# A change to a kernel

A Trainium2 kernel in raw Bass. Each change is traced through the code before it is run; then its result is given, and at the end why.

## The inputs

The reference program's inputs, by name, type and shape:

~~~text
x: float32 [128, 32, 256]
ctx_1024: float32 [128, 257, 256]
L0_xattn_Wq: float32 [256, 256]
L0_xattn_bq: float32 [256]
L0_xattn_Wk: float32 [256, 256]
L0_xattn_bk: float32 [256]
L0_xattn_Wv: float32 [256, 256]
L0_xattn_bv: float32 [256]
L0_attn_Wq: float32 [128, 256]
L0_attn_bq: float32 [128]
L0_attn_Wk: float32 [128, 256]
L0_attn_bk: float32 [128]
L0_attn_Wv: float32 [128, 256]
L0_attn_bv: float32 [128]
L0_attn_Wo: float32 [256, 128]
L0_attn_bo: float32 [256]
L0_ffn_w1: float32 [1024, 256]
L0_ffn_w2: float32 [256, 1024]
L1_xattn_wq: float32 [16, 16, 16]
L1_xattn_bq: float32 [16, 16]
L1_xattn_wk: float32 [16, 16, 16]
L1_xattn_bk: float32 [16, 16]
L1_xattn_wv: float32 [16, 16, 16]
L1_xattn_bv: float32 [16, 16]
L1_xattn_wo: float32 [256, 256]
L1_xattn_bo: float32 [256]
L1_attn_Wq: float32 [256, 256]
L1_attn_bq: float32 [256]
L1_attn_Wk: float32 [256, 256]
L1_attn_bk: float32 [256]
L1_attn_Wv: float32 [256, 256]
L1_attn_bv: float32 [256]
L1_ffn_router_w: float32 [8, 256]
L1_ffn_w1: float32 [8, 256, 1024]
L1_ffn_w2: float32 [8, 1024, 256]
~~~

## The kernel

This version passes the check below. Parts that the changes do not touch are left out, as marked.

~~~python
from contextlib import ExitStack
import numpy as np
import concourse.bass as bass
from concourse import mybir
F32 = mybir.dt.float32
BF16 = mybir.dt.bfloat16
U32 = mybir.dt.uint32
I32 = mybir.dt.int32
ALU = mybir.AluOpType
ACT = mybir.ActivationFunctionType
AX = mybir.AxisListType.X
P = 128
S = 32
# ... lines 14 to 42 left out
    def at(self, r, k):
        return r * self.per + k
# ... lines 45 to 47 left out
    tiles = t_in["x"].shape[0]
# ... lines 49 to 65 left out
        const, at = {}, 0
# ... lines 67 to 101 left out
    def at(self, tile, name):
        return tile * len(self.names) + self.names.index(name) + 1
# ... lines 104 to 118 left out
        self.tiles = tiles
# ... lines 120 to 383 left out
def stack_phase(nc, first, t_in, const, logits, ps, constants, consts_loaded, zero, contexts, w2, w2_in, table, table_in, tab_i, places, places_in, rt,
# ... lines 385 to 422 left out
    ATT = ("cross0", "self0", "self1")
    qT = {n: sb(f"{n}_qT", [P, H, P]) for n in ("cross0", "self0", "query1")}
# ... lines 425 to 427 left out
    masked = {n: small(n, "masked", S) for n in ATT[1:]}
# ... lines 429 to 434 left out
    probT = {n: sb(f"{n}_probT", [P, KT if n == "cross0" else 1, P]) for n in ATT}
# ... lines 436 to 493 left out
        "query1": ["normT", "q"],
        "self1": ["normT", "v", "probs"],
        "router": ["normT"]}.items()}
    dve_s = {n: Steps(sem("vector_" + n), v) for n, v in {
        "cross0": ["max", "inv", "att", "x"],
        "self0": ["masked", "max", "inv", "scaled", "probsT", "x"],
        "ffn_in": QUANT,
        "ffn": QUANT + ["x"],
        "self1_in": ["x"],
        "self1": ["q", "masked", "max", "turned", "probsT", "inv", "x5"],
        "router": ["logits"]}.items()}
    mom_s = {n: Steps(sem("vector_moments_" + n), ["stats", "moments"]) for n in LN_OF}
    norm_s = {n: Steps(sem("vector_norm_" + n), ["norm"]) for n in LN_OF}
    rstd_s = {n: Steps(sem("pool_rstd_" + n), ["var", "rstd"]) for n in LN_OF}
    bias_s = {n: Steps(sem("pool_bias_" + n), ["x_bias"]) for n in ("cross0", "self0", "query1", "self1")}
    blocks_s = Steps(sem("pool_query_blocks"), ["blocks"])
    def unit_sig(name, per=1):
        return sig(name, per * NB)
    s1_ps, m1_ok, e1_ok = unit_sig("x1_scores_in_psum"), unit_sig("x1_row_max", 2), unit_sig("x1_probs", RG)
    t1_ps, t1_ok = unit_sig("x1_probsT_in_psum", 2), unit_sig("x1_probsT_ready", 2)
    r1_ok, lv_ok = unit_sig("x1_row_sum_inverted"), unit_sig("x1_last_key_values")
    v1_ps, o1_ok = unit_sig("x1_values_in_psum"), unit_sig("x1_last_key_added")
    n1_ok, f1_ok = unit_sig("x1_values_scaled"), unit_sig("x1_values_turned")
    entries_in, table_ok, waits_carried = sem("entries_loaded"), sem("table_filled"), sem("table_waits_carried")
    GROUPS, routed = rt.GROUPS, rt.routed
    place, entries = rt.place, rt.entries
    def group_at(s, turn):
        for g, (first, n) in enumerate(GROUPS[:-2]):
            if s - (first + n + ROUTED_BEHIND) == turn:
                return g
    def tiles_scattered(s, early):
        for g, (first, n) in enumerate(GROUPS[:IN_FIRST]):
            places = [(i, False) for i in range(n)]
            if g == IN_FIRST - 1:
                places = [(i // 2, i % 2 == 1) for i in range(n)]
            for i, (turn, first_unit) in enumerate(places):
                if s == first + n + ROUTED_BEHIND + 4 + turn and early == first_unit:
                    yield first + i
    def bank(n):
# ... lines 533 to 539 stand in the diff
    def W_if(eng, t, s, k):
        if 0 <= t < tiles:
            W(eng, s, t, k)
    def W_bank(eng, *before):
        for t, *readers in before:
            if 0 <= t < tiles:
                for s, k in readers:
                    W(eng, s, t, k)
                return
    def unit_before(t, u, d):
        return (t, u - d) if u >= d else (t - 1, u - d + NB)
    def halves(ap):
        return ap[:, 0:H * P].rearrange("p (h t) -> p h t", h=H)
    CLOSING = {"s1_v_scores": 2, "s1_values": 2, "s1_out": 1, "s1_norm_T": 1, "ro_norm_T": 3, "s1_q": 1, "s1_qT": 2, "s1_masked": 2, "s1_turned": 2, "s1_inv": 2, "ro_norm": 3, "s1_x5": 2,
               "s1_x": 1, "s1_moments": 1, "ro_moments": 2, "s1_norm": 1, "s1_v": 2, "s1_probs": 2, "s1_bias": 2, "ro_rstd": 3, "s1_rstd": 1, "ro_logits": 4,
               "save_norm": 3, "save_x": 2}
    def at(t, step, *unit):
        name = step.__name__
        left = CLOSING.get(name, int(name in ("unit_own", "unit_scaled", "unit_turned") and unit[0] >= 2))
        if 0 <= t < tiles - left:
            step(t, *unit)
    SLOTS = range(-AHEAD, tiles + BEHIND)
    def tensor_steps(pe):
        mm = nc.tensor.matmul
        tr = nc.tensor.transpose
        def product(out, pairs):
            for n, (a, b) in enumerate(pairs):
                t = mm(out, a, b, start=n == 0, stop=n == len(pairs) - 1)
            return t
        def product_in_halves(out, pairs):
            for h in range(H):
                t = product(out[:, h * P:(h + 1) * P], [(a, b[:, h * P:(h + 1) * P]) for a, b in pairs])
            return t
        def route_counts(t):
            g = group_at(t, 2)
            if g is not None:
                W_bank(pe, (t + 4, (act_s["cross0"], "probs")), (t - 1, (dve_s["self1"], "x5")), (t - 2, (dve_s["self1"], "x5")))
                count_on_tensor(nc, pe, rt, const, g, bank(B["rw"]), g == IN_FIRST - 1)
            if t == TABLE_AT:
                W_bank(pe, (t + 4, (act_s["cross0"], "probs")), (t - 1, (dve_s["self1"], "x5")), (t - 2, (dve_s["self1"], "x5")))
                table_rows_on_tensor(nc, pe, rt, const, 0, bank(B["rw"]))
        def W_counts(t):
            g = group_at(t, 2)
            if g is not None:
                W(pe, routed, g, "where")
            if t == TABLE_AT:
                pe.wait_ge(rt.tab_ok, 2)
        def s1_out(t):
            W(pe, f1_ok, t, NB)
            product_in_halves(bank(B["s1_out"])[:, 0:D], [(outT[t % 2][:, k, :], x1_W[:, k, :]) for k in range(H)]).then_inc(pe_s["self1_in"].handle, 1)
        def s1_norm_T(t):
            W(pe, norm_s["self1"], t, "norm")
            W_bank(pe, (t + 3, (dve_s["self0"], "x")), (t - 3, (dve_s["router"], "logits")))
            for h in range(H):
                i = tr(bank(B["s1_norm_T"])[:, h * P:(h + 1) * P], xn["self1"][:, h * P:(h + 1) * P], ident[:])
            i.then_inc(pe_s["self1"].handle, 1)
        def s1_q(t):
            W(pe, act_s["self1"], t, "normT")
            for h in range(H):
                i = product(bank(B["s1_q"])[:, h * P:(h + 1) * P], [(a1_A[:, k, h * P:(h + 1) * P], xnT["self1"][:, k, :]) for k in range(H)])
            i.then_inc(pe_s["self1"].handle, 1)
        def s1_v_scores(t):
            W(pe, dve_s["self1"], t, "q")
            W_counts(t)
            W_bank(pe, (t + 3, (act_s["ffn"], "gelu1")), (t + 2, (act_s["query1"], "q")), (t - 1, (dve_s["self1"], "x5")))
            product(bank(B["s1_v_scores"])[:, 0:D], [(xnT["self1"][:, k, :], full["a1_Wv"][:, k, :]) for k in range(H)])
            for k in range(H):
                for b in range(NB):
                    i = mm(bank(B["s1_v_scores"])[b * S:(b + 1) * S, D:D + S], q1T[:, k, b * S:(b + 1) * S], xnT["self1"][:, k, b * S:(b + 1) * S], start=k == 0, stop=k == H - 1)
            i.then_inc(pe_s["self1"].handle, 1)
        def s1_values(t):
            W(pe, dve_s["self1"], t, "probsT")
            mm(bank(B["s1_values"])[:, 0:D], probT["self1"][:, 0, :], val["self1"][:], start=True, stop=True).then_inc(pe_s["self1"].handle, 1)
        def ro_norm_T(t):
            W(pe, norm_s["router"], t, "norm")
            W_bank(pe, (t + 3, (o1_ok, 2)), (t + 2, (o1_ok, 3)), (t - 1, (act_s["router"], "normT")))
            for h in range(H):
                i = tr(bank(B["ro_norm_T"])[:, h * P:(h + 1) * P], xn5[t % 2][:, h * P:(h + 1) * P], ident[:])
            i.then_inc(pe_s["router"].handle, 1)
        def ro_logits(t):
            W(pe, act_s["router"], t, "normT")
            W_bank(pe, (t + 3, (dve_s["self1_in"], "x")), (t + 2, (dve_s["self1"], "q")), (t - 1, (dve_s["router"], "logits")))
            product(bank(B["ro_logits"])[:, 0:EXP], [(xnT["router"][:, k, :], router[:, k, :]) for k in range(H)]).then_inc(pe_s["router"].handle, 1)
        return product, product_in_halves, route_counts, W_counts, s1_out, s1_norm_T, s1_q, s1_v_scores, s1_values, ro_norm_T, ro_logits
    def vector_steps(dve):
# ... lines 625 to 633 left out
        def masked_max(part, t, src, scale, mask):
            v_.scalar_tensor_tensor(masked[part][:], src, scale, mask[:], ALU.mult, ALU.add).then_inc(dve_s[part].handle, 1)
            W(dve, dve_s[part], t, "masked")
            v_.tensor_reduce(nmax[part][:], masked[part][:], AX, ALU.max, negate=True).then_inc(dve_s[part].handle, 1)
# ... lines 638 to 640 left out
        def unit_own(t, u):
# ... lines 642 to 646 left out
            v_.tensor_tensor(own[q][:], bank(B[f"V{u}"])[:, 0:OWN], lastv[q][:], ALU.add).then_inc(o1_ok.handle, 1)
        def unit_turned(t, u):
            W(dve, n1_ok, t, u + 1)
            v_.transpose(outT[t % 2][:, :, u * S:(u + 1) * S], scaled[u % 2][:].rearrange("p (j c) -> p j c", j=H)).then_inc(f1_ok.handle, 1)
        def s1_x(t):
            W(dve, pe_s["self1_in"], t, "out")
            W(dve, bias_s["query1"], t, "x_bias")
            v_.tensor_tensor(x4[:], bank(B["s1_out"])[:, 0:D], xb3[t % 2][:], ALU.add).then_inc(dve_s["self1_in"].handle, 1)
# ... lines 655 to 659 left out
        def s1_qT(t):
            W(dve, pe_s["self1"], t, "q")
            v_.tensor_tensor(q1T[:], halves(bank(B["s1_q"])), a1_c[:].unsqueeze(2).broadcast_to([P, H, P]), ALU.add).then_inc(dve_s["self1"].handle, 1)
        def s1_masked(t):
            W(dve, act_s["self1"], t, "v")
            masked_max("self1", t, bank(B["s1_v_scores"])[:, D:D + S], float(D) ** -0.5, const["band"])
        def in_blocks(ap):
            return ap.rearrange("p (b k) -> p b k", b=NB)
        def s1_turned(t):
# ... lines 669 to 672 left out
        def s1_inv(t):
            inverse_sum("self1", t)
        def s1_x5(t):
# ... lines 676 to 680 left out
            v_.scalar_tensor_tensor(x5[q][:], bank(B["s1_values"])[:, 0:D], rinv["self1"][:], xb["self1"][:], ALU.mult, ALU.add).then_inc(dve_s["self1"].handle, 1)
# ... lines 682 to 684 left out
        def ro_norm(t):
# ... lines 686 to 690 left out
        return moments, normalise, masked_max, inverse_sum, unit_own, unit_turned, s1_x, s1_moments, s1_norm, s1_qT, s1_masked, in_blocks, s1_turned, s1_inv, s1_x5, ro_moments, ro_norm, ro_logits
    def scalar_steps(act):
        A = nc.scalar.activation
        def s1_norm_T(t):
            W(act, pe_s["self1"], t, "normT")
            A(xnT["self1"][:], halves(bank(B["s1_norm_T"])), ACT.Copy).then_inc(act_s["self1"].handle, 1)
        def s1_v(t):
            W(act, pe_s["self1"], t, "v_scores")
            A(val["self1"][:], bank(B["s1_v_scores"])[:, 0:D], ACT.Copy).then_inc(act_s["self1"].handle, 1)
        def s1_probs(t):
            W(act, dve_s["self1"], t, "max")
            A(prob["self1"][:], masked["self1"][:], ACT.Exp, bias=nmax["self1"][:], accum_out=rsum["self1"][:]).then_inc(act_s["self1"].handle, 1)
        def ro_norm_T(t):
            W(act, pe_s["router"], t, "normT")
            A(xnT["router"][:], halves(bank(B["ro_norm_T"])), ACT.Copy).then_inc(act_s["router"].handle, 1)
        return s1_norm_T, s1_v, s1_probs, ro_norm_T
    def gpsimd_steps(pool):
# ... lines 708 to 723 left out
        def unit_scaled(t, u):
# ... lines 725 to 728 left out
            W(pool, o1_ok, t, u + 1)
            tt(scaled[q][:].rearrange("p (r d) -> p r d", r=RG), own[q][:].rearrange("p (r d) -> p r d", r=RG),
               rinv1[q][:].unsqueeze(2).broadcast_to([P, RG, DH]), ALU.mult).then_inc(n1_ok.handle, 1)
        return inverse_std, plus_bias, s1_rstd, s1_bias, ro_rstd, unit_scaled
    def sync_steps(sp):
# ... lines 734 to 739 left out
        def load_w2(t):
            W(sp, o1_ok, t, NB)
# ... lines 742 to 748 left out
    with nc.Block() as block:
        @block.sync
        def _(sp):
# ... lines 752 to 771 left out
            def next_batch(t, b):
                if t + RING < tiles:
                    W(sp, o1_ok, t, b + 1)
# ... lines 775 to 825 left out
        def _(pe):
# ... lines 827 to 866 left out
            product, product_in_halves, route_counts, W_counts, s1_out, s1_norm_T, s1_q, s1_v_scores, s1_values, ro_norm_T, ro_logits = tensor_steps(pe)
            def c0_norm_T(t):
                W(pe, norm_s["cross0"], t, "norm")
                W_bank(pe, (t - 4, (o1_ok, 3)), (t - 2, (act_s["ffn"], "gelu0")), (t - 1, (act_s["cross0"], "q")))
                for h in range(H):
                    i = tr(bank(B["c0_norm_T"])[:, h * P:(h + 1) * P], xn["cross0"][:, h * P:(h + 1) * P], ident[:])
                i.then_inc(pe_s["cross0"].handle, 1)
            def c0_q(t):
# ... lines 875 to 877 left out
                for h in range(H):
                    i = product(bank(B["c0_q"])[:, h * P:(h + 1) * P], [(x0_A[:, k, h * P:(h + 1) * P], xnT["cross0"][:, k, :]) for k in range(H)])
                i.then_inc(pe_s["cross0"].handle, 1)
            def c0_scores(t):
# ... lines 882 to 885 left out
                W_counts(t - 5)
                W_bank(pe, (t - 5, (dve_s["self1"], "x5")), (t - 2, (act_s["ffn"], "gelu1")), (t - 1, (act_s["cross0"], "probs")))
                pe.wait_ge(c_in[m], (t - m) // RING * C_IN + C_FIRST)
                for k in range(H):
                    for b in range(NB):
                        i = mm(bank(B["c0_scores"])[b * S:(b + 1) * S, 0:KEYS], qT["cross0"][:, k, b * S:(b + 1) * S], cT[m][:, b, k, :], start=k == 0, stop=k == H - 1)
                i.then_inc(pe_s["cross0"].handle, 1)
                if t == 0:
                    setup_scales()
            def c0_probs_T(t):
                if t == 0:
                    keep_busy(1)
                W(pe, act_s["cross0"], t, "probs")
                W_bank(pe, (t - 3, (o1_ok, 1)), (t - 1, (dve_s["self0"], "masked")))
                for k in range(KT):
                    i = tr(bank(B["c0_probs_T"])[:, k * P:(k + 1) * P], prob["cross0"][:, k * P:(k + 1) * P], ident[:])
                i.then_inc(pe_s["cross0"].handle, 1)
            def c0_values(t):
                if t == 0:
                    keep_busy(1)
                W(pe, act_s["cross0"], t, "probsT")
                for k in range(KT):
                    for b in range(NB):
                        i = mm(bank(B["c0_values"])[b * S:(b + 1) * S, 0:D], probT["cross0"][:, k, b * S:(b + 1) * S], cn[t % RING][:, b, k, :], start=k == 0, stop=k == KT - 1)
                i.then_inc(pe_s["cross0"].handle, 1)
            def c0_att_T(t):
                if t == 0:
                    keep_busy(1)
                W(pe, dve_s["cross0"], t, "att")
                for h in range(H):
                    i = tr(bank(B["c0_att_T"])[:, h * P:(h + 1) * P], att[:, h * P:(h + 1) * P], ident[:])
                i.then_inc(pe_s["cross0"].handle, 1)
            def c0_out(t):
                if t == 0:
                    keep_busy(1)
                W(pe, act_s["cross0"], t, "attT")
                product_in_halves(bank(B["c0_out"])[:, 0:D], [(attT["cross0"][:, k, :], full["x0_Wv"][:, k, :]) for k in range(H)]).then_inc(pe_s["cross0"].handle, 1)
                if t == 0:
# ... lines 924 to 930 stand in the diff
            def s0_qkv(t):
                if t == 0:
                    pe.wait_ge(wload, 16 * NW)
                W(pe, act_s["self0"], t, "normT")
                b = bank(B["s0_qkv"])
                for n, w in enumerate(("a0_Wq_T", "a0_Wk_T")):
                    product(b[:, n * P:(n + 1) * P], [(a0_qkv[w][:, k, :], xnT["self0"][:, k, :]) for k in range(H)])
                product(b[:, 2 * P:3 * P], [(xnT["self0"][:, k, :], a0_qkv["a0_Wv_T"][:, k, :]) for k in range(H)]).then_inc(pe_s["self0"].handle, 1)
            def s0_scores(t):
                W(pe, act_s["self0"], t, "qkv")
                for b in range(NB):
                    i = mm(bank(B["s0_scores"])[b * S:(b + 1) * S, 0:S], qT["self0"][:, 0, b * S:(b + 1) * S], kT[:, 0, b * S:(b + 1) * S], start=True, stop=True)
                i.then_inc(pe_s["self0"].handle, 1)
            def s0_values(t):
                W(pe, dve_s["self0"], t, "probsT")
                W_bank(pe, (t - 6, (dve_s["router"], "logits")), (t - 3, (dve_s["self1_in"], "x")), (t - 1, (dve_s["self0"], "x")))
                mm(bank(B["s0_values"])[:, 0:P], val["self0"][:, 0:HD], probT["self0"][:, 0, :], start=True, stop=True).then_inc(pe_s["self0"].handle, 1)
            def s0_out(t):
                W(pe, act_s["self0"], t, "attT")
                mm(bank(B["s0_out"])[:, 0:D], attT["self0"][:, 0, :], a0_woT[:], start=True, stop=True).then_inc(pe_s["self0"].handle, 1)
            def ff_in_T(t):
                W(pe, dve_s["ffn_in"], t, "quant")
                W_counts(t - 3)
                W_bank(pe, (t - 1, (act_s["query1"], "q")), (t + 1, (act_s["cross0"], "probs")))
                dst = bank(B["ff_in_T"]).bitcast(BF16)
                for h in range(H):
                    i = tr(dst[:, h * P:(h + 1) * P], xq[:, h * P:(h + 1) * P], identb[:])
                i.then_inc(pe_s["ffn_in"].handle, 1)
            def ff_up0(t):
                if t == 0:
                    pe.wait_ge(su_q, SU_Q)
                W(pe, act_s["ffn_in"], t, "inT")
                W_bank(pe, (t - 5, (act_s["router"], "normT")), (t - 2, (o1_ok, 2)), (t - 1, (dve_s["ffn"], "x")), (t + 1, (act_s["cross0"], "q")))
                product(bank(B["ff_up0"]), [(xqT[:, k, :], fw[0][:, k, 0:FF // 2]) for k in range(H)]).then_inc(pe_s["ffn"].handle, 1)
            def ff_up1(t):
                product(bank(B["ff_up1"]), [(xqT[:, k, :], fw[0][:, k, FF // 2:FF]) for k in range(H)]).then_inc(pe_s["ffn"].handle, 1)
            def ff_hidden_T(t):
                W(pe, dve_s["ffn"], t, "quant")
                W_bank(pe, (t + 2, (act_s["cross0"], "q")), (t - 2, (o1_ok, 3)))
# ... lines 970 to 976 left out
            def q1_norm_T(t):
                W(pe, norm_s["query1"], t, "norm")
                W_counts(t - 2)
                W_bank(pe, (t + 2, (act_s["cross0"], "probs")), (t - 3, (dve_s["self1"], "x5")))
                for h in range(H):
                    i = tr(bank(B["q1_norm_T"])[:, h * P:(h + 1) * P], xn["query1"][:, h * P:(h + 1) * P], ident[:])
                i.then_inc(pe_s["query1"].handle, 1)
            def q1_q(t):
                if t == 0:
                    pe.wait_ge(su_cp, SU_CP)
                W(pe, act_s["query1"], t, "normT")
                for h in range(H):
                    i = mm(bank(B["q1_q"])[:, h * P:(h + 1) * P], x1_B[:, h, :], xnT["query1"][:, h, :], start=True, stop=True)
                i.then_inc(pe_s["query1"].handle, 1)
            def unit_scores(t, u):
                if u == 0:
                    W(pe, blocks_s, t, "blocks")
                last = unit_before(t, u, 1)
                W_if(pe, last[0], t1_ok, 2 * last[1] + 2)
                for r in range(RG):
                    for h in range(H):
                        i = mm(ps[h * HS:(h + 1) * HS, r, 0:KEYS], qblk[t % 2][r * GD:(r + 1) * GD, h, u, :, :].rearrange("p e q -> p (e q)"),
                               cT[t % RING][r * GD:(r + 1) * GD, u, h, :], start=True, stop=True)
                i.then_inc(s1_ps.handle, 1)
            def unit_probs_T(t, u, j):
                W(pe, e1_ok, t, RG * u + 2 * j + 2)
                for r in (2 * j, 2 * j + 1):
                    for n in range(KT):
                        i = tr(ps[:, r, n * P:(n + 1) * P], p1[u % 2][:, r, n * P:(n + 1) * P], ident[:])
                i.then_inc(t1_ps.handle, 1)
            def values_of(t, u, b):
                W(pe, t1_ok, t, 2 * u + 2)
                for r in range(RG):
                    for n in range(KT):
                        for head in range(H * HG):
                            lo = head // HG * P + r * GD + head % HG * DH
                            rows_of = slice(head * S, (head + 1) * S)
                            i = mm(b[rows_of, r * DH:(r + 1) * DH], p1T[u % 2][:, r, n, rows_of], cn[t % RING][:, u, n, lo:lo + DH], start=n == 0, stop=n == KT - 1)
# ... lines 1015 to 1027 stand in the diff
                at(s + 1, ff_hidden_T)
                at(s - 4, ro_logits)
                at(s + 2, s0_scores)
                at(s, unit_scores, 2)
                at(s + 3, c0_scores)
                at(s, unit_values, 0)
                at(s + 1, ff_down)
                at(s, unit_probs_T, 2, 0)
                route_counts(s - 1)
                at(s + 3, c0_probs_T)
                at(s + 2, s0_values)
                at(s, unit_probs_T, 2, 1)
                at(s + 2, s0_out)
                at(s, unit_scores, 3)
                at(s + 1, q1_norm_T)
                at(s + 3, c0_values)
                at(s, unit_values, 1)
                at(s + 1, q1_q)
                at(s - 1, s1_norm_T)
                at(s + 3, c0_att_T)
                at(s - 3, ro_norm_T)
                at(s, unit_probs_T, 3, 0)
                at(s, unit_probs_T, 3, 1)
                at(s + 3, c0_out)
                at(s + 2, ff_in_T)
                at(s - 1, s1_q)
                at(s + 2, ff_up0)
# ... lines 1055 to 1071 stand in the diff
        @block.scalar
        def _(act):
            A = nc.scalar.activation
            nc.scalar.dma_start(fw_raw[0].rearrange("p (h f) -> p h f", h=H), t_in["f1"].rearrange("(h p) f -> p h f", p=P)).then_inc(fw_in, 16)
            nc.scalar.dma_start(fw_raw[1].rearrange("p (k d) -> p k d", k=FK), t_in["f2"].rearrange("(k p) d -> p k d", p=P)).then_inc(fw_in, 16)
            for n in COLS:
                nc.scalar.dma_start(cols[n][:], t_in[n]).then_inc(setup_in, 16)
            for n in SETUP[2:]:
                nc.scalar.dma_start(setup_w[n], t_in[n].rearrange("(h p) d -> p h d", p=P)).then_inc(setup_in, 16)
            for n, buf in bd.items():
                nc.scalar.dma_start(buf, t_in[n]).then_inc(setup_in, 16)
            act.wait_ge(su_first, FIRST)
            def c0_norm_T(t):
                W(act, pe_s["cross0"], t, "normT")
                A(xnT["cross0"][:], halves(bank(B["c0_norm_T"])), ACT.Copy).then_inc(act_s["cross0"].handle, 1)
            def c0_q(t):
                W(act, pe_s["cross0"], t, "q")
                for h in range(H):
                    i = A(qT["cross0"][:, h, :], halves(bank(B["c0_q"]))[:, h, :], ACT.Identity, bias=x0_c[:, h:h + 1])
                i.then_inc(act_s["cross0"].handle, 1)
            def c0_probs(t):
                W(act, dve_s["cross0"], t, "max")
                A(prob["cross0"][:], bank(B["c0_scores"])[:, 0:KEYS], ACT.Exp, bias=nmax["cross0"][:], accum_out=rsum["cross0"][:]).then_inc(act_s["cross0"].handle, 1)
            def c0_probs_T(t):
                W(act, pe_s["cross0"], t, "probsT")
                A(probT["cross0"][:], halves(bank(B["c0_probs_T"])), ACT.Copy).then_inc(act_s["cross0"].handle, 1)
            def c0_att_T(t):
                W(act, pe_s["cross0"], t, "attT")
                A(attT["cross0"][:], halves(bank(B["c0_att_T"])), ACT.Copy).then_inc(act_s["cross0"].handle, 1)
            def s0_norm_T(t):
                W(act, pe_s["self0"], t, "normT")
                A(xnT["self0"][:], halves(bank(B["s0_norm_T"])), ACT.Copy).then_inc(act_s["self0"].handle, 1)
            def s0_qkv(t):
                if t == 0:
                    act.wait_ge(wload, 16 * NW)
                W(act, pe_s["self0"], t, "qkv")
                b = bank(B["s0_qkv"])
                A(qT["self0"][:, 0, :], b[:, 0:P], ACT.Identity, bias=a0_col["a0_bq"][:])
                A(kT[:, 0, :], b[:, P:2 * P], ACT.Identity, bias=a0_col["a0_bk"][:])
                A(val["self0"][:, 0:HD], b[:, 2 * P:3 * P], ACT.Copy).then_inc(act_s["self0"].handle, 1)
            def s0_probs(t):
                W(act, dve_s["self0"], t, "max")
                A(prob["self0"][:], masked["self0"][:], ACT.Exp, bias=nmax["self0"][:], accum_out=rsum["self0"][:]).then_inc(act_s["self0"].handle, 1)
# ... lines 1115 to 1120 left out
            def ff_gelu0(t):
                W(act, pe_s["ffn"], t, "up0")
                W(act, dve_s["ffn_in"], t, "dequant")
                A(hid[:, 0:FF // 2], bank(B["ff_up0"]), ACT.Gelu, scale=dq[:, 0:1]).then_inc(act_s["ffn"].handle, 1)
            def ff_gelu1(t):
                W(act, pe_s["ffn"], t, "up1")
                A(hid[:, FF // 2:FF], bank(B["ff_up1"]), ACT.Gelu, scale=dq[:, 0:1]).then_inc(act_s["ffn"].handle, 1)
# ... lines 1128 to 1150 left out
            s1_norm_T, s1_v, s1_probs, ro_norm_T = scalar_steps(act)
# ... lines 1152 to 1158 left out
            def slot(s):
# ... lines 1160 to 1175 left out
                at(s - 2, s1_norm_T)
                at(s - 4, ro_norm_T)
# ... lines 1178 to 1186 left out
                at(s + 3, c0_norm_T)
# ... lines 1188 to 1190 left out
                at(s + 2, s0_norm_T)
                at(s - 2, s1_probs)
                route_exp(s - 2)
                at(s + 3, c0_q)
# ... lines 1195 to 1206 left out
        def _(pool):
# ... lines 1208 to 1214 left out
            inverse_std, plus_bias, s1_rstd, s1_bias, ro_rstd, unit_scaled = gpsimd_steps(pool)
# ... lines 1216 to 1241 left out
                for h in range(H):
                    i = tt(qblk[t % 2][:, h], qT["query1"][:, h, :].rearrange("p (b q) -> p b q", b=NB).unsqueeze(2).broadcast_to([P, NB, HG, S]),
                           const["head_of_dim"][:].unsqueeze(1).unsqueeze(3).broadcast_to([P, NB, HG, S]), ALU.mult)
                i.then_inc(blocks_s.handle, 1)
            def unit_last(t, u):
                last = unit_before(t, u, 2)
                W_if(pool, last[0], o1_ok, last[1] + 1)
                W(pool, e1_ok, t, RG * u + RG)
                tt(lastv[u % 2][:].rearrange("p (r d) -> p r d", r=RG), lastk[t % RING][:, u, :].rearrange("p (r d) -> p r d", r=RG),
                   p1[u % 2][:, :, KEYS - 1:KEYS].broadcast_to([P, RG, DH]), ALU.mult).then_inc(lv_ok.handle, 1)
            pool.sem_inc(waits_carried, 1)
            def write_entry(t, k):
                g = [n for n, (first, _) in enumerate(GROUPS) if first <= t][-1]
                if (t, k) == (0, 0):
                    pool.wait_ge(entries_in, 16)
                    pool.wait_ge(table_ok, 16)
                if t == GROUPS[g][0] and k == 0:
                    W(pool, routed, g, "place")
                    pool.wait_ge(waits_carried, g + 1)
                    tt(rt.waiting[:], const["row"][:], const["row"][:], ALU.add).then_inc(waits_carried, 1)
                    pool.wait_ge(waits_carried, g + 2)
                nc.gpsimd.indirect_dma_start(table, bass.IndirectOffsetOnAxis(ap=place[:, t, k:k + 1], axis=0), entries[:, t, k, :], None).then_inc(table_in, 16)
            def scatter_behind(s, t_values, u_values):
                for t in tiles_scattered(s, u_values == 0):
                    W_if(pool, t_values, v1_ps, u_values + 1)
                    for k in range(TOPK):
                        write_entry(t, k)
            def first_gather(u):
                W(pool, first.from_ok, u, 1)
                pool.wait_ge(waits_carried, IN_FIRST + 1 + u)
                tt(rt.waiting[:], const["row"][:], const["row"][:], ALU.add).then_inc(waits_carried, 1)
                pool.wait_ge(waits_carried, IN_FIRST + 2 + u)
                nc.gpsimd.indirect_dma_start(first.xe[u][:], None, xnorm[0:IN_FIRST * GROUP].rearrange("t p d -> (t p) d"),
                                             bass.IndirectOffsetOnAxis(ap=first.from_ix[u][:], axis=0)).then_inc(first.xe_in[u], 16)
            def slot(s):
                at(s + 1, unit_scaled, 1)
                at(s + 2, q1_blocks)
                at(s + 1, unit_last, 3)
# ... lines 1280 to 1287 stand in the diff
                at(s - 1, ro_rstd)
# ... lines 1289 to 1294 stand in the diff
                scatter_behind(s, s + 2, 0)
                if s == tiles - 3:
                    first_gather(1)
                at(s + 3, q1_rstd)
                at(s + 6, c0_rstd)
                at(s + 4, ff_rstd)
                at(s + 2, unit_last, 2)
            for s in SLOTS:
                slot(s)
        @block.vector
        def _(dve):
            v_ = nc.vector
            dve.wait_ge(su_mm, 1)
            v_.tensor_copy(x0_A[:], ps[:, 0:2, 0:D]).then_inc(su_first, 1)
            v_.tensor_copy(x0_c[:], ps[:, 5, 0:H]).then_inc(su_first, 1)
            dve.wait_ge(first_in, 32)
            v_.tensor_scalar(rows["x0_bv"][:], rows["x0_bv"][:], float(D) ** -0.5, None, ALU.mult).then_inc(su_first, 1)
            v_.tensor_scalar(full["x0_Wv"][:], full["x0_Wv"][:], float(D) ** -0.5, None, ALU.mult).then_inc(su_first, 1)
            def setup_sizes():
                dve.wait_ge(consts_loaded, 16)
                v_.tensor_copy(identb[:], ident[:]).then_inc(su_q, 1)
                dve.wait_ge(fw_in, 32)
                for n in (0, 1):
                    v_.tensor_reduce(fw_abs[:, n:n + 1], fw_raw[n], AX, ALU.add, apply_absolute_value=True).then_inc(su_q, 1)
            def setup_scales():
                dve.wait_ge(su_mm, 2)
                v_.tensor_scalar(fw_scale[:], ps[:, 2, 2 * D - 2:2 * D], 1.0 / (D * FF), EPS, ALU.mult, ALU.max).then_inc(su_q, 1)
                dve.wait_ge(su_q, 4)
                v_.reciprocal(fw_inv[:], fw_scale[:]).then_inc(su_q, 1)
                dve.wait_ge(su_q, 5)
                for n in (0, 1):
                    v_.tensor_scalar(fw_raw[n], fw_raw[n], fw_inv[:, n:n + 1], MAGIC, ALU.mult, ALU.add).then_inc(su_q, 1)
            def setup_rounded():
                dve.wait_ge(su_q, 7)
                for n in (0, 1):
                    v_.tensor_scalar(fw_raw[n], fw_raw[n], MAGIC, 1.0, ALU.subtract, ALU.min).then_inc(su_q, 1)
            def setup_bias_rows():
                dve.wait_ge(setup_in, 16 * NS)
                for h in range(H):
# ... lines 1334 to 1351 left out
            moments, normalise, masked_max, inverse_sum, unit_own, unit_turned, s1_x, s1_moments, s1_norm, s1_qT, s1_masked, in_blocks, s1_turned, s1_inv, s1_x5, ro_moments, ro_norm, ro_logits = vector_steps(dve)
# ... lines 1353 to 1362 left out
                v_.tensor_reduce(nmax["cross0"][:], bank(B["c0_scores"])[:, 0:KEYS], AX, ALU.max, negate=True).then_inc(dve_s["cross0"].handle, 1)
# ... lines 1364 to 1369 left out
                v_.scalar_tensor_tensor(att[:], lastq[t % RING][:], prob["cross0"][:, KEYS - 1:KEYS], bank(B["c0_values"])[:, 0:D], ALU.mult, ALU.add).then_inc(dve_s["cross0"].handle, 1)
# ... lines 1371 to 1465 left out
                            rv.carry(g, *GROUPS[g])
                if (s, j) > (TOTAL_AT, 2) and (s, j) < (TABLE_AT, 2):
                    next(first_table, None)
                if (s, j) == (TABLE_AT, 2):
                    rv.rows(0, bank(B["rw"]), tab_i[0])
            def first_from(u):
                if u == 0:
                    dve.wait_ge(places_in[0], 16)
                column = dve.value_load(tab_i[0][0:1, bass.ds(u + P, 1)], min_val=0, max_val=EXP * tiles)
                v_.tensor_copy(first.from_ix[u][:], places[0][:, column, 0:1]).then_inc(first.from_ok.handle, 1)
            def slot(s):
                at(s, unit_own, 0)
                at(s + 1, ff_x)
                at(s + 1, q1_moments)
                routing(s - 1, 2)
                at(s + 3, c0_inv)
                at(s - 1, s1_norm)
                at(s, unit_turned, 0)
                at(s + 1, q1_norm)
                at(s + 2, s0_x)
                at(s, unit_max, 3, 0)
                at(s + 2, ff_moments)
                at(s, unit_max, 3, 1)
                at(s + 3, c0_att)
                at(s, unit_own, 1)
                at(s + 2, ff_norm)
                routing(s - 1, 3)
                at(s, unit_inverse, 2)
                at(s + 2, ff_quantise_in)
                at(s + 4, c0_norm)
                at(s, unit_inverse, 3)
                at(s + 3, c0_x)
                routing(s - 1, 4)
                at(s + 3, s0_moments)
                at(s + 5, c0_moments)
                at(s, unit_turned, 1)
                at(s - 1, s1_qT)
                at(s + 3, s0_norm)
# ... lines 1504 to 1510 stand in the diff
                if s == tiles - 2:
# ... lines 1512 to 1522 stand in the diff
                at(s + 1, unit_inverse, 0)
                at(s - 1, s1_x5)
                routing(s - 1, 7)
                routing(s, 0)
                at(s, s1_x)
                at(s, s1_moments)
                at(s - 1, ro_moments)
                at(s - 3, ro_logits)
                routing(s, 1)
                at(s + 3, s0_masked)
                at(s + 1, unit_inverse, 1)
                at(s + 1, unit_max, 2, 0)
                at(s + 1, unit_max, 2, 1)
                at(s + 4, c0_max)
                at(s + 3, s0_scaled)
            for s in SLOTS:
                slot(s)
    return sync_steps, tensor_steps, scalar_steps, gpsimd_steps, vector_steps
def expert_phase(nc, first, closing, t_in, const, ps, xnorm, table, table_in, places, places_in, tab_i, rt, w2, w2_in, out, tiles, blocks, cap, sem, sig, sb):
    ident = const["ident"]
    w1 = [first.w1, sb("w1_block1", [P, H, FF])]
    exp_table = sb("exp_table", [P, 1])
    hold = sb("rt_hold", [P, 1])
    gate_of = [sb(f"gate_of{b}", [P, 1]) for b in (0, 1)]
    from_ix, xe, w1_in, xe_in, from_ok = first.from_ix, first.xe, first.w1_in, first.xe_in, first.from_ok
    to_ix = [sb(f"to_ix{b}", [P, 1], U32) for b in (0, 1)]
    xeT = [sb(f"xeT{b}", [P, H, P]) for b in (0, 1)]
    heT = [sb(f"heT{b}", [P, FK, P]) for b in (0, 1)]
    ye = [sb(f"ye{b}", [P, D]) for b in (0, 1)]
    gate_ok = sig("block_gates_staged", 1)
    carried = sem("waits_carried")
    ye_out = [sem(f"block_out{b}") for b in (0, 1)]
    xeT_ps, xeT_ok, up_ps, heT_ok = sig("block_xT_in_psum", 1), sig("block_xT_ready", 1), sig("block_upT_in_psum", 2), sig("block_hiddenT", 2)
    y_ps, ye_ok = sig("block_y_in_psum", 1), sig("block_y", 1)
    LAST = len(rt.GROUPS) - 1
    LATE = tiles - IN_FIRST * GROUP
    first_n = whole_blocks(IN_FIRST * GROUP)
    STARTED = 3
# ... lines 1561 to 1585 left out
    with nc.Block() as block:
        @block.vector
        def _(dve):
# ... lines 1589 to 1591 left out
            moments, normalise, masked_max, inverse_sum, unit_own, unit_turned, s1_x, s1_moments, s1_norm, s1_qT, s1_masked, in_blocks, s1_turned, s1_inv, s1_x5, ro_moments, ro_norm, ro_logits = vector_steps(dve)
# ... lines 1593 to 1605 left out
                if not is_at(u, 0, 1):
                    dve.wait_ge(ye_out[b], (u - b) * 8)
                v_.tensor_copy(to_ix[b][:], places[round_of(u, n)][:, column(u, n), 0:1])
                v_.tensor_scalar(ye[b][:], ps[:, 3, 0:D], gate_of[b][:], None, ALU.mult).then_inc(ye_ok.handle, 1)
            def late_choice(g):
                for step in (rv.best, rv.shifted, rv.first_key, rv.first_top, rv.first_hot, rv.rest, rv.second, rv.second_key,
                             rv.second_rank, rv.second_top, rv.second_hot, rv.run_0, rv.run_1, rv.run_2, rv.run_3):
                    step(g, *rt.GROUPS[g])
            def late_places(g):
                if g == LAST:
                    next(second_table)
                for step in (rv.sum, rv.share, rv.where, rv.second_share, rv.held, rv.kept, rv.both, rv.gate,
                             rv.both_columns, rv.address, rv.address_sum, rv.whole, rv.column, rv.column_f, rv.place):
                    step(g, *rt.GROUPS[g])
                    if step == rv.where and g < LAST:
                        rv.carry(g, *rt.GROUPS[g])
            def rows_copy(u, b):
                W(dve, xeT_ps, u, 1)
                v_.tensor_copy(xeT[b][:].rearrange("p h t -> p (h t)"), ps[:, 2, 0:D]).then_inc(xeT_ok.handle, 1)
            def block_copies(u, b, n=None):
                if reaches(u, 1):
                    rows_copy(u + 1, 1 - b)
                if reaches(u, 3):
                    stage_from(u + 3, 1 - b, n)
                down_copy(u - 1, 1 - b, n)
                if reaches(u, 1):
                    stage_gates(u + 1, 1 - b, n)
                if is_at(u, 3):
                    late_choice(LAST - 1)
                if is_at(u, 5):
                    late_places(LAST - 1)
                if is_at(u, 6):
                    late_choice(LAST)
                if is_at(u, 9):
                    late_places(LAST)
                if is_at(u, 10, 11):
                    for _ in range(10):
                        next(second_table, None)
                if is_at(u, 13):
                    rv.rows(1, late_counts, tab_i[1])
                    dve.wait_ge(rt.tab_ok, 4)
            s1_qT(tiles - 2)
            rows_copy(0, 0)
            unit_own(tiles - 1, 2)
            unit_own(tiles - 1, 3)
            unit_turned(tiles - 1, 2)
            s1_masked(tiles - 2)
            unit_turned(tiles - 1, 3)
            stage_from(2, 0)
            s1_turned(tiles - 2)
            s1_inv(tiles - 2)
            ro_norm(tiles - 3)
            s1_x5(tiles - 2)
            s1_x(tiles - 1)
            s1_moments(tiles - 1)
            ro_moments(tiles - 2)
            ro_logits(tiles - 4)
            rows_copy(1, 1)
            s1_norm(tiles - 1)
            stage_from(3, 1)
            s1_qT(tiles - 1)
            stage_gates(0, 0)
            stage_gates(1, 1)
            s1_masked(tiles - 1)
            s1_turned(tiles - 1)
            s1_inv(tiles - 1)
            ro_norm(tiles - 2)
            s1_x5(tiles - 1)
            ro_moments(tiles - 1)
            ro_logits(tiles - 3)
            ro_norm(tiles - 1)
            ro_logits(tiles - 2)
            rows_copy(2, 0)
            stage_from(4, 0)
            ro_logits(tiles - 1)
            down_copy(0, 0)
            stage_gates(2, 0)
            rows_copy(3, 1)
            stage_from(5, 1)
            down_copy(1, 1)
            stage_gates(3, 1)
            skewed(dve, block_copies)
            down_copy(blocks - 1, (blocks - 1) % 2)
        @block.tensor
        def _(pe):
            mm = nc.tensor.matmul
            product, product_in_halves, route_counts, W_counts, s1_out, s1_norm_T, s1_q, s1_v_scores, s1_values, ro_norm_T, ro_logits = tensor_steps(pe)
# ... lines 1693 to 1742 left out
            s1_v_scores(tiles - 2)
            up(0, 0, 4)
            up(0, 4, 5)
            s1_values(tiles - 2)
            s1_out(tiles - 1)
# ... lines 1748 to 1751 left out
            s1_norm_T(tiles - 1)
            ro_norm_T(tiles - 3)
            s1_q(tiles - 1)
            up(1, 0, 3)
            s1_v_scores(tiles - 1)
            up(1, 3, 7)
            up(1, 7, 8)
            s1_values(tiles - 1)
            ro_logits(tiles - 3)
            ro_norm_T(tiles - 2)
# ... lines 1762 to 1765 left out
            ro_norm_T(tiles - 1)
# ... lines 1767 to 1774 left out
        def _(act):
            A = nc.scalar.activation
            s1_norm_T, s1_v, s1_probs, ro_norm_T = scalar_steps(act)
# ... lines 1778 to 1789 left out
            s1_norm_T(tiles - 1)
            ro_norm_T(tiles - 3)
# ... lines 1792 to 1795 left out
            ro_norm_T(tiles - 2)
            gelu(1, 1, 0)
            gelu(1, 1, 1)
            ro_norm_T(tiles - 1)
# ... lines 1800 to 1803 left out
        def _(pool):
            g = nc.gpsimd
            inverse_std, plus_bias, s1_rstd, s1_bias, ro_rstd, unit_scaled = gpsimd_steps(pool)
# ... lines 1807 to 1852 left out
            unit_scaled(tiles - 1, 2)
            unit_scaled(tiles - 1, 3)
# ... lines 1855 to 1941 left out
    tiles = B // NB
# ... lines 1943 to 1990 left out
~~~

## The check

Each version is built for the chip and then run in the instruction-level simulator with its race detector on. The run must end, and the outputs must be finite and agree with the reference within bounds. A version can fail by a data race, a semaphore race, a deadlock, NaN or inf, wrong values, a read of memory that it has not written, or a refusal by the build. The simulator fills memory that was never written with NaN and refuses most reads of bytes that still belong to an earlier tile. The race detector takes semaphore waits and drains, with what follows from them, as order. Queue order serves between TensorE's matmuls and transposes, except in the row-tile case below; on another engine it does not order a compute instruction's write after an earlier compute instruction's read, whatever the distance. It also counts as data races, when nothing orders them, two engines on one PSUM bank and 32-partition quadrant, reads included; two matmuls from different row tiles of one tiling mode into one bank and quadrant; and two Pool instructions in which different Q7 cores both read or both write the same 16 partitions, the cores being counted from each operand's start partition. A wait on an engine's compute instruction covers its earlier compute instructions. Most reads of SBUF or PSUM bytes last written under another tensor's name are refused, padding included.

## Change 1, to the kernel above

~~~diff
--- before.py
+++ after.py
@@ -533,7 +533,7 @@
         return ps[:, n, :]
     B = {"ff_hidden_T": 6, "ro_logits": 4, "s0_scores": 5, "c0_scores": 7, "V0": 5, "ff_down": 6, "rw": 7, "c0_probs_T": 5, "s0_values":
          4, "s0_out": 4, "q1_norm_T": 7, "c0_values": 5, "V1": 6, "q1_q": 7, "s1_norm_T": 4, "c0_att_T": 5, "ro_norm_T": 6, "c0_out": 5, "ff_in_T": 7,
-         "s1_q": 4, "ff_up0": 6, "ff_up1": 7, "V2": 6, "V3": 5, "s1_v_scores": 7, "c0_norm_T": 6, "s0_norm_T": 5, "c0_q": 6,
+         "s1_q": 4, "ff_up0": 6, "ff_up1": 7, "V2": 6, "V3": 4, "s1_v_scores": 7, "c0_norm_T": 6, "s0_norm_T": 5, "c0_q": 6,
          "s0_qkv": 5, "s1_values": 7, "s1_out": 4}
     def W(eng, s, r, k):
         eng.wait_ge(s.handle, s.at(r, k))
@@ -924,7 +924,6 @@
                     setup_folds()
             def s0_norm_T(t):
                 W(pe, norm_s["self0"], t, "norm")
-                W_bank(pe, (t - 3, (o1_ok, 4)))
                 for h in range(H):
                     i = tr(bank(B["s0_norm_T"])[:, h * P:(h + 1) * P], xn["self0"][:, h * P:(h + 1) * P], ident[:])
                 i.then_inc(pe_s["self0"].handle, 1)
@@ -1015,13 +1014,13 @@
                 i.then_inc(v1_ps.handle, 1)
             def unit_values(t, u):
                 if u == 0:
-                    W_bank(pe, (t + 2, (dve_s["self0"], "masked")), (t - 1, (o1_ok, 4)))
+                    W_bank(pe, (t + 2, (dve_s["self0"], "masked")), (t - 1, (o1_ok, 1)))
                 if u == 1:
                     W_bank(pe, (t + 1, (dve_s["ffn"], "x")), (t - 1, (o1_ok, 3)))
                 if u == 2:
                     W_bank(pe, (t + 2, (act_s["ffn"], "gelu0")), (t - 3, (act_s["router"], "normT")))
                 if u == 3:
-                    W_bank(pe, (t + 3, (dve_s["cross0"], "x")), (t, (o1_ok, 1)))
+                    W_bank(pe, (t - 1, (dve_s["self1"], "q")), (t + 2, (dve_s["self0"], "x")))
                 values_of(t, u, bank(B[f"V{u}"]))
             def slot(s):
                 at(s, unit_probs_T, 1, 1)
@@ -1055,17 +1054,17 @@
                 at(s + 2, ff_up1)
                 at(s + 1, unit_scores, 0)
                 at(s, unit_values, 2)
-                at(s, unit_values, 3)
                 at(s - 1, s1_v_scores)
                 at(s + 4, c0_norm_T)
                 at(s + 1, unit_probs_T, 0, 0)
                 at(s + 3, s0_norm_T)
                 at(s + 1, unit_probs_T, 0, 1)
                 at(s + 4, c0_q)
+                at(s, unit_values, 3)
                 at(s + 1, unit_scores, 1)
                 at(s + 3, s0_qkv)
+                at(s - 1, s1_values)
                 at(s, s1_out)
-                at(s - 1, s1_values)
                 at(s + 1, unit_probs_T, 1, 0)
             for s in SLOTS:
                 slot(s)
@@ -1280,8 +1279,7 @@
                 at(s + 4, s0_rstd)
                 at(s + 4, s0_bias)
                 at(s + 1, unit_scaled, 2)
-                at(s + 1, unit_scaled, 3)
-                scatter_behind(s, s + 1, 3)
+                scatter_behind(s, s + 1, 2)
                 at(s + 2, unit_last, 0)
                 at(s + 2, q1_bias)
                 at(s, s1_bias)
@@ -1289,6 +1287,7 @@
                 if s == tiles - 3:
                     first_gather(0)
                 at(s + 5, c0_bias)
+                at(s + 1, unit_scaled, 3)
                 at(s + 2, unit_last, 1)
                 at(s + 1, s1_rstd)
                 at(s + 2, unit_scaled, 0)
@@ -1504,7 +1503,6 @@
                 at(s + 1, unit_max, 0, 0)
                 at(s + 1, unit_max, 0, 1)
                 at(s, unit_own, 2)
-                at(s, unit_own, 3)
                 at(s + 2, ff_hidden_scale)
                 at(s, unit_turned, 2)
                 at(s - 1, s1_masked)
@@ -1512,11 +1510,12 @@
                     first_from(0)
                     first_from(1)
                 at(s + 2, ff_quantise_hidden)
+                at(s - 1, s1_turned)
+                at(s, unit_own, 3)
                 at(s + 1, unit_max, 1, 0)
-                at(s, unit_turned, 3)
-                at(s - 1, s1_turned)
                 routing(s - 1, 5)
                 at(s + 1, unit_max, 1, 1)
+                at(s, unit_turned, 3)
                 at(s - 1, s1_inv)
                 routing(s - 1, 6)
                 at(s - 2, ro_norm)
~~~

### Trace

1. The hunks in order.
 - Bank map: V3 moves from bank 5 to bank 4.
 - `s0_norm_T` loses its wait on `o1_ok` 4 (bank 5).
 - `unit_values` 0 falls back to `o1_ok` 1. `unit_values` 3 waits for `dve_s["self1"]` "q" of t-1, else `dve_s["self0"]` "x" of t+2.
 - PE slot: V3 moves behind `c0_q`, and `s1_values` goes before `s1_out`.
 - Pool slot: `unit_scaled` 3 moves behind `c0_bias`, and the scatter gates on `v1_ps` 3.
 - Vector slot: `unit_own` 3 moves behind `s1_turned`, and `unit_turned` 3 behind `unit_max` 1,1.

2. Bank 5, PE order in slot s: s0_scores(s+2), V0(s), c0_probs_T(s+3), c0_values, c0_att_T, c0_out, s0_norm_T(s+3), s0_qkv(s+3). Is `s0_norm_T` open without its wait? The last reader before it is `c0_x`. `W(pe, norm_s["self0"], t, "norm")` names a Vector compute instruction queued after `c0_x` of that tile, and a wait on an engine's compute instruction covers its earlier compute instructions. Closed.

3. V0 at t=tiles-2 has t+2=tiles, so it takes (tiles-3, `o1_ok` 1). In slot tiles-3 the tile s+3 does not exist, so V0(tiles-3) was the bank's last user and `unit_own` 0 its reader. Closed. For a middle tile "masked" of t+2 covers s0_scores. c0_probs_T(s+3) waits (t-3, `o1_ok` 1), the read of V0(s).

4. Bank 4 order: ro_logits(s-4), s0_values(s+2), s0_out(s+2), s1_norm_T(s-1), s1_q(s-1), V3(s), s1_out(s). At t=0 there is no s1_q(-1), and the fallback "x" of tile 2 is the reader of s0_out(2). At t=5 "q" of tile 4 is `s1_qT(4)`, the reader of s1_q(4). s1_out(t) waits `f1_ok` NB, and `unit_turned` 3 comes after `unit_own` 3. ro_logits in the next slot waits "x" of that s1_out. No bank conflict.

5. Do middle slots close a cycle? Vector has `s1_qT(s-1)`, own 2, masked, turned(s-1), own 3, max(s+1,1,0), max(1,1), `unit_turned` 3. PE issues s1_v_scores, V3, unit_scores(s+1,1), s1_values, s1_out. Own 3 needs V3, which needs the earlier q. The two maxima need unit_scores(s+1,1), after V3 and before s1_out. No cycle.

6. Pool: `unit_scaled` 3 now stands before `unit_last(s+1,1)`, whose wait is `o1_ok` 4 of tile s. Own 3 needs no Pool result behind that place in the printed lines. `unit_last(s+1,0)` needs `o1_ok` 3, which is own 2. The scaled/own reuse waits are left out. `s1_values` before `s1_out` needs "probsT", from `s1_turned`, which precedes own 3. Its bank 7 readers are covered, since masked waits for "v". Closed.

7. Last trip, t=tiles-1. `unit_values` is absent from CLOSING, so PE issues V3(tiles-1) in the stack phase's `with nc.Block()`, slot tiles-1. It first waits for "q" of tiles-2. Who increments it? CLOSING gives "s1_qT": 2, so the stack block's Vector stream issues it only for t < tiles-2. `s1_qT(tiles-2)` is the first Vector step listed after the helpers in `expert_phase`, inside a second `with nc.Block()`. Its producer s1_q(tiles-2) does run in the first block, because "s1_q" is 1.

8. Could Vector simply run ahead into the second block? The Trainium skill does not say how a Block ends. The printed cut is telling. PE defers s1_v_scores(tiles-2), which needs this q. Pool defers `unit_scaled` 2 and 3 of tiles-1, which need deferred own 2 and 3. Even saves are deferred with their producers. The first block's former V3(tiles-1) waited for (t, `o1_ok` 1), and own 0 is not deferred. V2(tiles-1) waits for router "normT" of tiles-4, also inside. Each printed wait of the first block that was checked is met within it, as a join of the engines between blocks requires. The new wait is the exception found.

9. With that join, PE stands at V3(tiles-1) waiting for a Vector instruction that starts only after PE has left the block. Vector reaches the end and waits for PE. The semaphore never reaches q of tiles-2. This does not depend on timing. Without a join, Vector would issue `s1_qT(tiles-2)` and PE would continue.

10. Weighing: no unordered bank access, illegal operand or unwritten read appears. The one exposed place is the cross-block wait of the last tile's V3, and the consistent split of deferred steps points to a join. The forecast is a hang at the end of the stack block, with the unseen block exit as the remaining doubt.

Verdict before the run: it deadlocks (chance of passing: 27 in 100).

### Result

The version deadlocked.

~~~text
DeadlockException: Deadlock detected!
simulate(): machine quiescent with 5 timeline(s) still parked — deadlock:
  Core 0: PE waits for DVE, DVE waits for PL, PL waits for PE.
  The program has branches, so an instruction said to be still to come may never run.
  Core 0: PE is stuck at I-11786 (EventSemaphore, just before kernel.py:1013): vector_self1 (Sem163) is 210 and must be >= 211. DVE I-22907 (TensorTensor, kernel.py:662) would add 1, but comes 2 instructions after I-22897, where DVE is stuck; 13 more instructions would add to it.
  Core 0: DVE is stuck at I-22897 (EventSemaphore, just before kernel.py:662): barrier_Pool_Activation_PE_DVE_SP_release (Sem97) is 0 and must be >= 1. PL I-22902 (EventSemaphore) would add 4, but comes 1 instruction after I-22901, where PL is stuck; 1 more instruction would add to it.
  Core 0: PL is stuck at I-22901 (EventSemaphore, just after kernel.py:1249): barrier_Pool_Activation_PE_DVE_SP_gather (Sem96) is 3 and must be >= 4. PE I-22894 (Drain, just before kernel.py:1695) would add 1, but comes 34 instructions after I-11786, where PE is stuck; 4 more instructions would add to it.
  Core 0: SP is stuck at I-22899 (EventSemaphore, just before kernel.py:1892): barrier_Pool_Activation_PE_DVE_SP_release (Sem97) is 0 and must be >= 1. PL I-22902 (EventSemaphore) would add 4, but comes 1 instruction after I-22901, where PL is stuck; 1 more instruction would add to it.
  ... the rest is left out
~~~

## Trying a fix

Steps 7 to 9 of the trace found this fault. PE waits for `vector_self1` 211 and reads 210; that count is "q" of tile tiles-2, held back by `"s1_qT": 2`. DVE and PL are parked on the barrier semaphores 97 and 96 between the blocks. Issuing that `s1_qT` in the first block cures it.

~~~diff
--- before.py
+++ after.py
@@ -551,5 +551,5 @@
     def halves(ap):
         return ap[:, 0:H * P].rearrange("p (h t) -> p h t", h=H)
-    CLOSING = {"s1_v_scores": 2, "s1_values": 2, "s1_out": 1, "s1_norm_T": 1, "ro_norm_T": 3, "s1_q": 1, "s1_qT": 2, "s1_masked": 2, "s1_turned": 2, "s1_inv": 2, "ro_norm": 3, "s1_x5": 2,
+    CLOSING = {"s1_v_scores": 2, "s1_values": 2, "s1_out": 1, "s1_norm_T": 1, "ro_norm_T": 3, "s1_q": 1, "s1_qT": 1, "s1_masked": 2, "s1_turned": 2, "s1_inv": 2, "ro_norm": 3, "s1_x5": 2,
                "s1_x": 1, "s1_moments": 1, "ro_moments": 2, "s1_norm": 1, "s1_v": 2, "s1_probs": 2, "s1_bias": 2, "ro_rstd": 3, "s1_rstd": 1, "ro_logits": 4,
                "save_norm": 3, "save_x": 2}
@@ -1644,5 +1644,4 @@
                     rv.rows(1, late_counts, tab_i[1])
                     dve.wait_ge(rt.tab_ok, 4)
-            s1_qT(tiles - 2)
             rows_copy(0, 0)
             unit_own(tiles - 1, 2)
~~~

In slot tiles-1 Vector now issues `s1_qT(tiles - 2)` after `s1_q` of that tile, which PE places before V3, so the count reaches 211 inside the block and V3 still waits for the read of bank 4. Removing the deferred call keeps one increment per tile. The risk left is a hidden user of bank 4 early in `expert_phase`, before `unit_own(tiles - 1, 3)` reads V3; the printed users wait, so a pass is likely. Chance of passing: 86 in 100.

The patched version passed the check.

The pass confirms that the last V3 wait can be met inside the first block, and that no hidden early user of bank 4 in `expert_phase` fails the check; the patched version was not run on a chip. It cures the fault and keeps all of change 1. It gives up one deferral: Vector must see `s1_q(tiles-2)` finish before the block ends. The alternative, V3(tiles-1) in `expert_phase`, would need `unit_values` there, which is local to the first block.

## Why change 1 failed

A wait inside a block must be met by an instruction before that block's barrier; for `s1_qT`, `CLOSING` decides on which side it stands. Before the change, the last tile's V3 waited for `unit_own` 0 of its own tile, which is not deferred, and bank 4 could hold `s1_q(tiles-2)` across the barrier. A chip would hang too (not run): the Trainium skill's page "Debugging Trainium Hangs" names unsatisfiable semaphore waits as a usual cause.

The trace in hindsight. The forecast was right, and step 7 decided it. Step 8 was an inference: the block exit is not printed, and the join was read from how deferred steps are split. The message settles that doubt with the barrier's gather and release semaphores, and bears out step 9. Steps 5 and 6 leaned partly on left-out lines. The pass of the patched version supports their finding of no cycle, and steps 2 to 4 on the banks, for the simulated run.

To carry over. When a change gives a bank's user a new wait, evaluate it for the last tile and check that the step which increments the semaphore is issued before the same block's closing barrier, and not deferred by a table such as `CLOSING`.
